# A change to a kernel

A Trainium2 kernel in raw Bass. Each change is traced through the code before it is run; then its result is given, and at the end why.

## The inputs

From the reference program:

~~~python
kernel_name = 'mk_gnn_preln_d1_gnn_r8_2c2952'
_drawn_inputs = setup_inputs
def setup_inputs(seed: int=0):
    np.random.seed(seed)
    _w = jnp.asarray
    def _rec_inputs():
        import jax
        import jax.numpy as jnp
        _gk = jax.random.key(seed)
        x = -0.0003713 + 1 * jax.random.normal(jax.random.fold_in(_gk, 1), (6250, 128), jnp.float32)
        _s = jax.random.randint(jax.random.fold_in(_gk, 2), (100000,), 0, 6250, jnp.int32)
        _d = jax.random.randint(jax.random.fold_in(_gk, 3), (100000,), 0, 6250, jnp.int32)
        _loop = jnp.arange(6250, dtype=jnp.int32)
        src = jnp.concatenate([_s, _d, _loop])
        dst = jnp.concatenate([_d, _s, _loop])
        _o = jnp.argsort(dst, stable=True)
        src = src[_o]
        dst = dst[_o]
        edge_attr_64 = -8.16379e-05 + 0.999858 * jax.random.normal(jax.random.fold_in(_gk, 12), (206250, 64), jnp.float32)
        return (x, src, dst, edge_attr_64)
    x, src, dst, edge_attr_64 = _rec_inputs()
    def _L0_gnn_setup():
        import jax, jax.numpy as jnp
        import numpy as np
        N_NODES = 12500
        N_EDGES = 200000
        NDIM_IN = 128
        EDIMS = 64
        NDIM_OUT = 128
        NUM_HEADS = 4
        HEAD_DIM = NDIM_OUT // NUM_HEADS
        key = jax.random.key(seed)
        ks = jax.random.split(key, 10)
        in_dim = NDIM_IN + EDIMS
        b1 = float(np.sqrt(6.0 / (in_dim + NDIM_OUT)))
        b2 = float(np.sqrt(6.0 / (NDIM_OUT + NDIM_OUT)))
        bav = float(np.sqrt(6.0 / (NUM_HEADS + HEAD_DIM)))
        return {'nfeats': jax.random.normal(ks[0], (N_NODES, NDIM_IN), dtype=jnp.float32), 'efeats': jax.random.normal(ks[1], (N_EDGES, EDIMS), dtype=jnp.float32), 'src': jax.random.randint(ks[2], (N_EDGES,), 0, N_NODES, dtype=jnp.int32), 'dst': jax.random.randint(ks[3], (N_EDGES,), 0, N_NODES, dtype=jnp.int32), 'W_proj_w': jax.random.uniform(ks[4], (NDIM_OUT, in_dim), jnp.float32, -b1, b1), 'W_proj_b': jnp.zeros((NDIM_OUT,), jnp.float32), 'attn_vec': jax.random.uniform(ks[5], (NUM_HEADS, HEAD_DIM), jnp.float32, -bav, bav), 'W_out_w': jax.random.uniform(ks[6], (NDIM_OUT, NDIM_OUT), jnp.float32, -b2, b2), 'W_out_b': jnp.zeros((NDIM_OUT,), jnp.float32), 'ln_gamma': jnp.ones((NDIM_OUT,), jnp.float32), 'ln_beta': jnp.zeros((NDIM_OUT,), jnp.float32)}
    _L0_gnn_all = _L0_gnn_setup()
    _L0_gnn_in = {k: v for k, v in _L0_gnn_all.items() if k in ('W_proj_w', 'W_proj_b', 'attn_vec', 'W_out_w', 'W_out_b', 'ln_gamma', 'ln_beta')}
    del _L0_gnn_all
    return {'x': x, 'src': src, 'dst': dst, 'edge_attr_64': edge_attr_64, 'L0_gnn_W_proj_w': _L0_gnn_in['W_proj_w'], 'L0_gnn_W_proj_b': _L0_gnn_in['W_proj_b'], 'L0_gnn_attn_vec': _L0_gnn_in['attn_vec'], 'L0_gnn_W_out_w': _L0_gnn_in['W_out_w'], 'L0_gnn_W_out_b': _L0_gnn_in['W_out_b'], 'L0_gnn_ln_gamma': _L0_gnn_in['ln_gamma'], 'L0_gnn_ln_beta': _L0_gnn_in['ln_beta']}
def setup_inputs(seed=0):
    import zlib
    import numpy as np
    out = dict(_drawn_inputs(seed))
    spreads = {'L0_gnn_W_proj_b': (0.0, 0.1),
     'L0_gnn_W_out_b': (0.0, 0.1),
     'L0_gnn_ln_gamma': (1.0, 0.2),
     'L0_gnn_ln_beta': (0.0, 0.1)}
    factors = {}
    for name, (base, spread) in spreads.items():
        noise = np.random.default_rng([zlib.crc32(name.encode()), seed]).standard_normal(out[name].shape)
        drawn = base * np.exp(spread * noise) if base else spread * noise
        out[name] = jnp.asarray(drawn.astype(out[name].dtype))
    for name, factor in factors.items():
        out[name] = (out[name] * factor).astype(out[name].dtype)
    return out
~~~

## The kernel

This version passes the check below. Parts that the changes do not touch are left out, as marked.

~~~python
from contextlib import ExitStack
import concourse.bass as bass
from concourse import mybir
F32 = mybir.dt.float32
I32 = mybir.dt.int32
ALU = mybir.AluOpType
ACT = mybir.ActivationFunctionType
AX_X = mybir.AxisListType.X
P = 128
N, E, D, ED = 6250, 206250, 128, 64
H, HD = 4, 32
ROW = D + H
GT = 32
Q = 8
QT = GT // Q
WIN = 20
RING = 3
NT = -(-N // P)
# ... lines 19 to 31 stand in the diff
DST_COLS = slice(P, P + GT)
SRC_COLS = slice(P + GT, P + 2 * GT)
BOUNDS = slice(P + 2 * GT, P + 4 * GT + 1)
NI = P + 4 * GT + 1
NB = 2 * GT + 1
NEG = -1e30
EPS = 1e-5
BF16 = mybir.dt.bfloat16
def build(nc, x, ints, ee, w_proj, b_proj, attn, w_out, b_out, gamma, beta, out):
    table = nc.dram_tensor("table", (NPAD, ROW), F32, kind="Internal").ap()
    o_dram = nc.dram_tensor("o_dram", (P, NPAD), F32, kind="Internal").ap()
    with ExitStack() as ctx:
        def sb(name, shape, dt=F32):
            return ctx.enter_context(nc.sbuf_tensor(name, shape, dt))
        def sem(name):
            return ctx.enter_context(nc.semaphore(name))
        rows = sb("rows", [P, RING, GT, ROW])
        ee_sb = sb("ee_sb", [P, RING, GT // 2 * P])
        ints_sb = sb("ints_sb", [P, RING, NI], I32)
        acc = sb("acc", [P, 2, NPAD])
        x_sb = sb("x_sb", [P, NG * 4, D])
        h_ring = sb("h_ring", [P, 2, 4, D])
        ht_ring = sb("ht_ring", [P, 2, 4 * D])
# ... lines 55 to 61 stand in the diff
        proj_sb = sb("proj_sb", [P, D + 2 * ED])
        wout_sb = sb("wout_sb", [P, D])
        rhs_set = sb("rhs_set", [P, ROW])
        b_col = sb("b_col", [P, 1])
        a_col = sb("a_col", [P, 1])
        b_rep = sb("b_rep", [P, P])
        w_node = sb("w_node", [P, ROW])
        w_edge = sb("w_edge", [P, ROW])
        bias_row = sb("bias_row", [P, ROW])
# ... lines 71 to 78 left out
        rstd = sb("rstd", [P, NG * 4])
        shift = sb("shift", [P, NG * 4])
        dst_s = sb("dst_s", [P, P])
        bnd_s = sb("bnd_s", [P, NB])
# ... lines 83 to 85 left out
        nb_masks = sb("nb_masks", [P, 3, NB])
        junk_bounds = sb("junk_bounds", [P, 3, NB])
        junk = sb("junk", [P, 2, P])
        local = sb("local", [P, 2])
        spread = sb("spread", [P, NB])
        full = sb("full", [P, 3])
# ... lines 92 to 96 left out
        span = sb("span", [1, RING], I32)
        dst_rel = sb("dst_rel", [P, RING, GT])
        logit = sb("logit", [P, H, GT])
        centred = sb("centred", [P, H, GT])
        ex = sb("ex", [P, RING, H, GT])
        one_hot = sb("one_hot", [P, RING, GT, WIN], BF16)
        sx = sb("sx", [P, 4, QT, H, WIN])
        sx_sum = sb("sx_sum", [P, 2, 2, H, WIN])
# ... lines 105 to 112 stand in the diff
        table_sb = rows[:, :, :, :].rearrange("p r t c -> p (r t) c")
        ps_a = ctx.enter_context(nc.psum_tensor("ps_a", [P, 2, 2, 512], F32))
        ps_c = ctx.enter_context(nc.psum_tensor("ps_c", [P, 2, 512], F32))
        ps_d = ctx.enter_context(nc.psum_tensor("ps_d", [P, 512], F32))
        ps_b = ctx.enter_context(nc.psum_tensor("ps_b", [P, 512], F32))
        e_t = ps_b[:, 0:P]
        max_back = ps_b[:, P:2 * P]
        bounds_max = ps_b[:, 2 * P:2 * P + NB]
# ... lines 121 to 124 left out
        consts_step = sem("consts_step")
        consts_done = sem("consts_done")
# ... lines 127 to 149 left out
        ints_ready = [sem(f"ints_ready{r}") for r in range(RING)]
        ee_ready = [sem(f"ee_ready{r}") for r in range(RING)]
        gathered = [[sem(f"gathered{r}_{q}") for q in range(Q)] for r in range(RING)]
        pe_group = sem("pe_group")
        dve_group = sem("dve_group")
        projected = sem("projected")
        added = sem("added")
# ... lines 157 to 164 left out
        carry_done = sem("carry_done")
# ... lines 166 to 176 left out
        sx_done = sem("sx_done")
        sum_done = sem("sum_done")
        pair_done = sem("pair_done")
        in_acc = sem("in_acc")
        rescaled = sem("rescaled")
        x_rel = sem("x_rel")
        x_hot = sem("x_hot")
        x_sx = sem("x_sx")
        x_sum = sem("x_sum")
        x_agg = sem("x_agg")
        x_drained = sem("x_drained")
# ... lines 188 to 194 stand in the diff
        z_done = sem("z_done")
        o_psum = sem("o_psum")
        o_added = sem("o_added")
        relu_done = sem("relu_done")
        f_stats = sem("f_stats")
# ... lines 200 to 204 left out
        f_gamma = sem("f_gamma")
        y_done = sem("y_done")
        y_out = sem("y_out")
        block = ctx.enter_context(nc.Block())
        def rounds(eng, body):
# ... lines 210 to 218 stand in the diff
                if g in before:
                    before[g]()
                step(g, g % 2)
            with eng.Fori(first // 2, NG // 2) as it:
                for k in range(2):
                    step(it * 2 + k, k)
            for g in range(NG - 1, NG + lag):
                step(g, g % 2)
        def there(g):
            return not isinstance(g, int) or 0 <= g < NG
        def table_psum(k):
            return ps_a[:, k, :, 0:2 * ROW]
        def turn_psum(k):
            return ps_b if k else ps_d
# ... lines 233 to 236 left out
        def _(sp):
            sp.dma_start(x_sb[:, 0:8, :], xr[:, 0:8, :]).then_inc(x_first, 16)
            sp.dma_start(bo_row[:, :], b_out.partition_broadcast(P)).then_inc(w_loaded, 16)
            sp.dma_start(ga_row[:, :], gamma.partition_broadcast(P)).then_inc(w_loaded, 16)
            sp.dma_start(be_row[:, :], beta.partition_broadcast(P)).then_inc(w_loaded, 16)
            def load(it, r, windows, after, after2):
                s = it * RING + r
                sp.wait_ge(pe_group, s + 1)
                sp.wait_ge(dve_group, s + 1)
                sp.dma_start(ints_sb[:, r, :], ints[bass.ds(s, 1)].rearrange("a p c -> (a p) c")).then_inc(ints_ready[r], 16)
                sp.dma_start(ee_sb[:, r, :], ee[bass.ds(s, 1)].rearrange("a p c -> (a p) c")).then_inc(ee_ready[r], 16)
            def store_table(g, k):
                sp.wait_ge(tb_done, g + 1)
                sp.dma_start(table[bass.ds(g * 4 * P, 4 * P), :].rearrange("(j p) c -> p j c", p=P),
                             table_sb[:, bass.ds(g * 4, 4), :]).then_inc(table_out, 16)
            node_groups(sp, store_table)
            rounds(sp, load)
            sp.wait_ge(pe_group, NS - 1 + RING)
# ... lines 255 to 260 stand in the diff
                    first = g * 4 * P
                    sp.dma_start(out[first:N, :], x_sb[0:N - first, g * 4, :]).then_inc(y_out, 16)
                else:
                    sp.dma_start(out[bass.ds(g * 4 * P, 4 * P), :].rearrange("(i p) f -> p i f", p=P),
                                 x_sb[:, bass.ds(g * 4, 4), :]).then_inc(y_out, 16)
            node_groups(sp, store_out)
            sp.wait_ge(y_out, 16 * NG)
        @block.gpsimd
        def _(pool):
            nc.gpsimd.memset(ident[:, :], 0.0).then_inc(consts_step, 1)
            nc.gpsimd.memset(head_block[:, :], 1.0).then_inc(consts_step, 1)
            nc.gpsimd.memset(ones[:, :], 1.0).then_inc(consts_done, 1)
            nc.gpsimd.memset(eps_col[:, :], EPS).then_inc(consts_done, 1)
# ... lines 274 to 290 stand in the diff
                pool.wait_ge(ht_done, g + 1)
                pool.sem_inc(passed_pool, 1)
                nc.gpsimd.tensor_copy(h_t[:, bass.ds(g * 4 * P, 4 * P)], ht_ring[:, k, :]).then_inc(ht_kept, 1)
            node_groups(pool, keep)
            def gather(it, r, windows, after, after2):
                s = it * RING + r
                pool.wait_ge(ints_ready[r], it * 16 + 16)
# ... lines 298 to 301 left out
                for q in range(windows):
                    for j in range(q * QT, q * QT + QT):
                        pool.indirect_dma_start(
                            out=rows[:, r, j, :], out_offset=None, in_=table,
                            in_offset=bass.IndirectOffsetOnAxis(
                                ap=ints_sb[:, r, P + GT + j:P + GT + j + 1], axis=0),
                        ).then_inc(gathered[r][q], 16)
            pool.wait_ge(table_out, 16 * NG)
            rounds(pool, gather)
            pool.wait_ge(pe_group, NS - 1 + RING)
            nc.gpsimd.memset(back_sel, 0.0).then_inc(sel_zero, 1)
            pool.wait_ge(sel_zero, 1)
# ... lines 314 to 321 stand in the diff
                pool.wait_ge(normed, g + 1)
                pool.sem_inc(passed_pool, 1)
                nc.gpsimd.tensor_tensor(rs, rs, ga_row[:, :].unsqueeze(1).to_broadcast([P, 4, D]),
                                        ALU.mult).then_inc(f_gamma, 1)
                pool.wait_ge(f_gamma, g + 1)
# ... lines 327 to 330 left out
        def _(act):
            act.dma_start(proj_sb[:, 0:D + ED], w_proj).then_inc(w_loaded, 16)
            act.dma_start(proj_sb[:, D + ED:D + 2 * ED], w_proj[:, D:D + ED]).then_inc(w_loaded, 16)
# ... lines 334 to 336 left out
            act.dma_start(x_sb[:, 8:NG * 4, :], xr[:, 8:NG * 4, :]).then_inc(x_rest, 16)
            act.wait_ge(consts_done, 2)
            def node_part(g, k):
# ... lines 340 to 342 left out
                if there(g - 2):
                    if not (isinstance(g, int) and g < 4):
# ... lines 345 to 348 left out
                if there(g - 1):
                    act.wait_ge(ln_done, g)
                    for j in range(4):
                        i = (g - 1) * 4 + j
                        last = nc.scalar.activation(h_ring[:, 1 - k, j, :], tile(x_sb, i), ACT.Relu,
                                                    bias=shift[:, bass.ds(i, 1)], scale=rstd[:, bass.ds(i, 1)])
                    last.then_inc(h_done, 1)
            node_groups(act, node_part, lag=2)
            act.wait_ge(tb_psum, NG)
            def bring_back(g, k):
                act.wait_ge(ht_kept, NG)
                if not (isinstance(g, int) and g < 2):
                    act.wait_ge(o_pre_psum, g - 1)
                nc.scalar.copy(ht_ring[:, k, :], h_t[:, bass.ds(g * 4 * P, 4 * P)]).then_inc(ht_again, 1)
            node_groups(act, bring_back)
# ... lines 364 to 370 stand in the diff
                nc.scalar.activation(decay[:, :], decay_log[:, :], ACT.Exp).then_inc(decay_done, 1)
                act.wait_ge(centred_done, s + 1)
                nc.scalar.activation(ex[:, r, :, :], centred[:, :, :], ACT.Exp).then_inc(ex_done, 1)
            exps(0, 0, Q)
            def group(it, r, windows, after, after2):
                if after:
                    exps(it * RING + r + 1, (r + 1) % RING, after)
            rounds(act, group)
            def final_part(g, k):
# ... lines 380 to 386 left out
                if there(g - 3):
                    act.wait_ge(f_ln, g - 2)
                    for j in range(4):
                        i = (g - 3) * 4 + j
                        last = nc.scalar.activation(tile(res, i), tile(res, i), ACT.Identity,
                                                    bias=shift[:, bass.ds(i, 1)], scale=rstd[:, bass.ds(i, 1)])
                    last.then_inc(normed, 1)
            node_groups(act, final_part, lag=3)
        @block.tensor
        def _(pe):
            pe.sem_inc(pe_group, RING)
            pe.sem_inc(pair_done, 2)
            def weights():
                pe.wait_ge(set_ready, 3)
                nc.tensor.matmul(ps_a[:, 0, 0, 0:ROW], proj_sb[:, 0:D], rhs_set[:, :], start=True, stop=True).then_inc(set_mm, 1)
                nc.tensor.matmul(ps_a[:, 0, 1, 0:ROW], proj_sb[:, D:D + 2 * ED], rhs_set[:, :], start=True, stop=True).then_inc(set_mm, 1)
                nc.tensor.matmul(ps_a[:, 1, 0, 0:ROW], b_rep[:, :], rhs_set[:, :], start=True, stop=True).then_inc(set_mm, 1)
                nc.tensor.matmul(ps_a[:, 1, 1, 0:D], wout_sb[:, :], ident[:, :], start=True, stop=True).then_inc(set_mm, 1)
            def node_part(g, k):
                if there(g - 2):
                    pe.wait_ge(ht_done, g - 1)
                    if not (isinstance(g, int) and g < 4):
                        pe.wait_ge(tb_done, g - 3)
                    for j in range(4):
                        last = nc.tensor.matmul(table_psum(k)[:, j // 2, (j % 2) * ROW:(j % 2 + 1) * ROW],
                                                ht_ring[:, k, j * P:(j + 1) * P], w_node[:, :], start=True, stop=True)
                    last.then_inc(tb_psum, 1)
                if there(g - 1):
                    pe.wait_ge(h_done, g)
                    if not (isinstance(g, int) and g < 3):
                        pe.wait_ge(ht_done, g - 2)
                    for j in range(4):
                        last = nc.tensor.transpose(turn_psum(1 - k)[:, j * P:(j + 1) * P], h_ring[:, 1 - k, j, :], ident[:, :])
                    last.then_inc(ht_psum, 1)
            node_groups(pe, node_part, lag=2, before={1: weights, 2: lambda: pe.wait_ge(weights_done, 4)})
            def pre_output(g, k):
                pe.wait_ge(ht_again, g + 1)
                if not (isinstance(g, int) and g < 2):
                    pe.wait_ge(o_pre, g - 1)
                for j in range(4):
                    last = nc.tensor.matmul(ps_c[:, k, j * P:(j + 1) * P], ht_ring[:, k, j * P:(j + 1) * P],
                                            w_out_t[:, :], start=True, stop=True)
                last.then_inc(o_pre_psum, 1)
            node_groups(pe, pre_output)
            pe.wait_ge(o_pre, NG)
            pe.wait_ge(tb_done, NG)
            def project(n, q, r, it):
                if q == 0:
                    pe.wait_ge(ee_ready[r], it * 16 + 16)
                if not (isinstance(n, int) and n < 2):
                    pe.wait_ge(added, n - 1)
                for j in (0, 2, 1, 3):
                    half = j // 2
                    t = q * 2 + j % 2
                    last = nc.tensor.matmul(ps_a[:, q % 2, half, (j % 2) * ROW:(j % 2 + 1) * ROW],
                                            ee_sb[half * ED:(half + 1) * ED, r, t * P:(t + 1) * P],
                                            w_edge[half * ED:(half + 1) * ED, :], start=True, stop=True)
                last.then_inc(projected, 1)
            for q in range(Q):
                project(q, q, 0, 0)
            passes = pe.alloc_register("pe_passes")
            pe.reg_mov(passes, 0)
            def turn_logits(s):
                pe.wait_ge(packed, s + 1)
                nc.tensor.transpose(e_t, logit[:, :, :].rearrange("p h j -> p (h j)"), ident[:, :]).then_inc(e_turned, 1)
            def spread_bounds(s):
                pe.wait_ge(spread_done, s + 1)
                nc.tensor.matmul(bounds_max, head_block[:, :], spread[:, :], start=True, stop=True).then_inc(bounds_done, 1)
# ... lines 455 to 457 left out
            turn_logits(0)
            spread_bounds(0)
            turn_maxima(0)
            project(Q, 0, 1, 0)
            project(Q + 1, 1, 1, 0)
            def group(it, r, windows, after, after2):
                s = it * RING + r
                r1, it1 = (r + 1) % RING, it + (r + 1) // RING
# ... lines 466 to 473 stand in the diff
                        pe.wait_ge(in_acc, n + 2)
                    window(r, q, q % 4, (q // 2) % 2)
# ... lines 476 to 491 stand in the diff
                        for q in range(Q):
                            pe.wait_ge(x_sum, done * Q + q + 1)
                            window(r, q, q % 2, 0)
                            window_den(q, 1, 0).then_inc(x_agg, 1)
                        pe.reg_add(passes, passes, 1)
                pe.drain().then_inc(pe_group, 1)
            def window(r, q, k, bank):
                first = (q % 2) * H * WIN
                for j in range(QT):
                    nc.tensor.matmul(ps_c[:, bank, first:first + H * WIN], rows[:, r, q * QT + j, 0:D],
                                     sx[:, k, j, :, :].rearrange("p h n -> p (h n)"), start=j == 0, stop=j == QT - 1)
            def window_den(q, count, bank):
                first = (2 + q % 2) * H * WIN
                return nc.tensor.matmul(ps_c[:, bank, first:first + count * H * WIN], ones[:, :],
# ... lines 506 to 531 stand in the diff
                    pe.wait_ge(z_done, g)
                    if g >= 3:
                        pe.wait_ge(o_added, g - 2)
                    for j in range(4):
                        last = nc.tensor.matmul(ps_a[:, k, 0, j * P:(j + 1) * P], z_buf[:, k, j * P:(j + 1) * P],
                                                w_out_t[:, :], start=True, stop=True)
                    last.then_inc(o_psum, 1)
            for g in range(NG + 1):
                out_part(g)
        @block.vector
        def _(dve):
            v = nc.vector
            def hold(what, value):
                dve.wait_ge(what, value)
                dve.sem_inc(passed, 1)
            dve.sem_inc(dve_group, RING)
            dve.sem_inc(in_acc, 4)
# ... lines 549 to 555 stand in the diff
                v.tensor_scalar(rhs_set[:, D:ROW], head_block[:, :].rearrange("p (h d) -> p h d", h=H)[:, :, 0],
                                a_col[:, 0:1], None, ALU.mult).then_inc(set_ready, 1)
                v.tensor_scalar(b_rep[:, :], ones[:, :], b_col[:, 0:1], None, ALU.mult).then_inc(set_ready, 1)
                v.tensor_reduce(diag[:, :], ident[:, :].rearrange("p (h k) -> p k h", h=H), AX_X, ALU.add).then_inc(set_step, 1)
                dve.wait_ge(set_mm, 4)
                v.tensor_copy(w_node[:, :], ps_a[:, 0, 0, 0:ROW]).then_inc(weights_done, 1)
                v.tensor_copy(w_edge[:, :], ps_a[:, 0, 1, 0:ROW]).then_inc(weights_done, 1)
                v.tensor_copy(bias_row[:, :], ps_a[:, 1, 0, 0:ROW]).then_inc(weights_done, 1)
                v.tensor_copy(w_out_t[:, :], ps_a[:, 1, 1, 0:D]).then_inc(weights_done, 1)
                hold(weights_done, 4)
            def moments(src, g, k, stats_sem, mv_sem):
                for j in range(4):
                    v.bn_stats(stats[:, k, j, :], tile(src, g * 4 + j)).then_inc(stats_sem, 1)
# ... lines 569 to 571 left out
            def scale_shift(g, k, std_sem, rstd_sem, ln_sem):
                dve.wait_ge(std_sem, g + 1)
                v.reciprocal(rstd[:, bass.ds(g * 4, 4)], std4[:, k, :]).then_inc(rstd_sem, 1)
                dve.wait_ge(rstd_sem, g + 1)
                v.scalar_tensor_tensor(out=shift[:, bass.ds(g * 4, 4)], in0=mv4[:, k, :, 0], scalar=-1.0,
                                       in1=rstd[:, bass.ds(g * 4, 4)], op0=ALU.mult, op1=ALU.mult).then_inc(ln_sem, 1)
            def node_part(g, k):
                if there(g):
                    moments(x_sb, g, k, stats_done, mv4_done)
                if there(g - 3):
                    dve.wait_ge(tb_psum, g - 2)
                    v.tensor_tensor(table_sb[:, bass.ds((g - 3) * 4, 4), :].rearrange("p (a b) c -> p a (b c)", a=2),
                                    table_psum(1 - k),
                                    bias_row[:, :].unsqueeze(1).to_broadcast([P, 4, ROW]).rearrange("p (a b) c -> p a b c", a=2),
# ... lines 586 to 591 left out
            node_groups(dve, node_part, lag=3, before={1: weights, 2: wait_rest})
# ... lines 593 to 597 left out
            dve.wait_ge(table_out, 16 * NG)
            node_groups(dve, pre_output)
            dve.wait_ge(ht_again, NG)
            v.memset(acc[:, :, :], 0.0).then_inc(acc_zero, 1)
            v.tensor_tensor(x_sb[:, :, :], x_sb[:, :, :], be_row[:, :].unsqueeze(1).to_broadcast([P, NG * 4, D]),
# ... lines 603 to 605 left out
            def add_rows(n, q, r, it):
                dve.wait_ge(projected, n + 1)
                dve.wait_ge(gathered[r][q], it * 16 * QT + 16 * QT)
                g = rows[:, r, q * QT:(q + 1) * QT, :].rearrange("p (a b) c -> p a (b c)", a=2)
                v.tensor_tensor(g, g, ps_a[:, q % 2, :, 0:2 * ROW], ALU.add).then_inc(added, 1)
            for q in range(Q):
                add_rows(q, q, 0, 0)
# ... lines 613 to 615 left out
            def make_hot(r, done):
                v.tensor_tensor(one_hot[:, r, :, :], iota_f[:, :].unsqueeze(1).to_broadcast([P, GT, WIN]),
                                dst_rel[:, r, :].unsqueeze(2).to_broadcast([P, GT, WIN]), ALU.is_equal).then_inc(done, 1)
            def make_sx(r, q, k, done):
                v.tensor_tensor(sx[:, k, :, :, :],
                                one_hot[:, r, q * QT:(q + 1) * QT, :].unsqueeze(2).to_broadcast([P, QT, H, WIN]),
                                ex[:, r, :, q * QT:(q + 1) * QT].rearrange("p h t -> p t h").unsqueeze(3).to_broadcast([P, QT, H, WIN]),
                                ALU.mult).then_inc(done, 1)
# ... lines 624 to 626 left out
            def drain(k, node, done):
                for h in range(H):
                    mine = slice(h * HD, (h + 1) * HD)
                    first = (k % 2) * H * WIN + h * WIN
                    a = acc[mine, :, bass.ds(node, WIN)]
                    last = v.tensor_tensor(a, a, ps_c[mine, k // 2, 0:4 * H * WIN].rearrange(
                        "p (a b) -> p a b", a=2)[:, :, first:first + WIN], ALU.add)
                last.then_inc(done, 1)
            def first_node(r, q):
                base = P + 2 * GT + q * 2 * QT
                return dve.value_load(ints_sb[0:1, r, base:base + 1], min_val=0, max_val=PAD_DST)
            def add_windows(s, r, first, last):
# ... lines 639 to 646 stand in the diff
            def prepare(s, it, r, windows):
                iv = ints_sb[:, r, :]
                dve.wait_ge(ints_ready[r], it * 16 + 16)
                v.tensor_scalar(dst_s[:, :], iv[:, DST_ROWS], 1e30, None, ALU.mult).then_inc(scaled, 1)
                v.tensor_scalar(bnd_s[:, :], iv[:, BOUNDS], 1e30, None, ALU.mult).then_inc(scaled, 1)
                tile_bounds = iv[:, BOUNDS][:, 0:2 * GT].rearrange("p (q c) -> p q c", q=Q)
                v.tensor_tensor(spans[0:1, :], tile_bounds[0:1, :, 2 * QT - 1], tile_bounds[0:1, :, 0],
                                ALU.subtract).then_inc(spans_done, 1)
                v.tensor_tensor(dst_rel[:, r, :].rearrange("p (q t) -> p q t", q=Q),
                                iv[:, DST_COLS].rearrange("p (q t) -> p q t", q=Q),
                                tile_bounds[:, :, 0:1].to_broadcast([P, Q, QT]), ALU.subtract).then_inc(rel_done, 1)
                dve.wait_ge(scaled, s * 2 + 2)
                v.tensor_tensor(new_seg[:, 1:P], dst_s[:, 0:P - 1], dst_s[:, 1:P], ALU.subtract).then_inc(masked, 1)
                v.tensor_scalar(not_first[:, :], dst_s[:, :], dst_s[:, 0:1], NEG, ALU.not_equal, ALU.mult).then_inc(masked, 1)
                v.tensor_scalar(not_last[:, :], dst_s[:, :], dst_s[:, P - 1:P], NEG, ALU.not_equal, ALU.mult).then_inc(masked, 1)
                for m, node in enumerate((dst_s[:, 0:1], dst_s[:, P - 1:P], bnd_s[:, NB - 1:NB])):
                    v.tensor_scalar(nb_masks[:, m, :], bnd_s[:, :], node, NEG, ALU.not_equal, ALU.mult).then_inc(masked, 1)
# ... lines 664 to 668 left out
            def local_maxima(s):
                dve.wait_ge(masked, s * 6 + 6)
                hold(e_turned, s + 1)
                for m, mask in enumerate((not_first, not_last)):
                    v.tensor_tensor_reduce(junk[:, m, :], e_t, mask[:, :], 1.0, 0.0, ALU.add, ALU.max,
                                           local[:, m:m + 1]).then_inc(local_done, 1)
                dve.wait_ge(local_done, s * 2 + 2)
# ... lines 676 to 689 stand in the diff
                                     ALU.add, ALU.max).then_inc(max_done, 1)
            def centre(s):
# ... lines 692 to 744 stand in the diff
                        dve.wait_ge(x_hot, done + 1)
                        for q in range(Q):
                            make_sx(r, q, q % 2, x_sx)
                            dve.wait_ge(x_sx, done * Q + q + 1)
                            sum_sx(q % 2, x_sum)
                            node = first_node(r, q)
                            dve.wait_ge(x_agg, done * Q + q + 1)
                            dve.reg_alu(at, node + off, NPAD - WIN, ALU.min)
                            drain(q % 2, dve.snap(at, min_val=0, max_val=NPAD - WIN), x_drained)
# ... lines 754 to 770 stand in the diff
                if there(g):
                    cols = bass.ds(g * 4 * P, 4 * P)
                    dve.wait_ge(rec_psum, g + 1)
                    if not (isinstance(g, int) and g < 2):
                        dve.wait_ge(o_psum, g - 1)
                    v.tensor_tensor(z_buf[:, k, :], acc[:, 0, cols], ps_a[:, k, 1, :], ALU.mult).then_inc(z_done, 1)
# ... lines 777 to 784 left out
                if there(g - 3):
                    scale_shift(g - 3, 1 - k, f_std, f_rstd, f_ln)
            node_groups(dve, final_part, lag=3)
def kernel(x, src, dst, edge_attr_64, L0_gnn_W_proj_w, L0_gnn_W_proj_b, L0_gnn_attn_vec, L0_gnn_W_out_w,
           L0_gnn_W_out_b, L0_gnn_ln_gamma, L0_gnn_ln_beta):
# ... lines 790 to 804 stand in the diff
        dst_t.transpose(0, 2, 1),
# ... lines 806 to 815 stand in the diff
    arrays = {
        "x_in": x_p, "ints_in": ints, "ee_in": ee_t, "w_proj_in": L0_gnn_W_proj_w, "b_proj_in": L0_gnn_W_proj_b,
        "attn_in": L0_gnn_attn_vec, "w_out_in": L0_gnn_W_out_w, "b_out_in": L0_gnn_W_out_b,
        "gamma_in": L0_gnn_ln_gamma, "beta_in": L0_gnn_ln_beta,
    }
    arrays = {k: np.ascontiguousarray(a) for k, a in arrays.items()}
    nc = bacc.Bacc("TRN2", target_bir_lowering=False, num_devices=1)
    args = [nc.dram_tensor(k, a.shape, mybir.dt.from_np(a.dtype), kind="ExternalInput").ap() for k, a in arrays.items()]
# ... lines 824 to 826 left out
~~~

## The check

Each version is built for the chip and then run in the instruction-level simulator with its race detector on. The run must end, and the outputs must be finite and agree with the reference within bounds. A version can fail by a data race, a semaphore race, a deadlock, NaN or inf, wrong values, a read of memory that it has not written, or a refusal by the build. The simulator fills memory that was never written with NaN and refuses most reads of bytes that still belong to an earlier tile.

## Change 1, to the kernel above

~~~diff
--- before.py
+++ after.py
@@ -19,13 +19,14 @@
 NG = -(-NT // 4)
 NPAD = NG * 4 * P
 DC = 2 * P
-HALF = (NG + 1) // 2
-CH = HALF * 4 * P // DC
+CH = NPAD // DC
 TILES = -(-E // P)
 NS = -(-TILES // GT)
 assert NS % RING == 0 and H * GT == P and Q * QT == GT and NG % 2 == 1
 LOOPS = NS // RING - 1
-Q_LAST = -(-(TILES - (NS - 1) * GT) // QT)
+Q_PREV = Q // 2
+Q_LAST = -(-TILES // QT) - (NS - 2) * Q - Q_PREV
+assert Q_PREV % 4 == 0 and 2 <= Q_LAST <= Q
 PAD_DST = N
 LEAD_DST = N + 1
 DST_ROWS = slice(0, P)
@@ -55,7 +56,6 @@
         ident = sb("ident", [P, P])
         head_block = sb("head_block", [P, P])
         ones = sb("ones", [P, P])
-        head_pick = sb("head_pick", [P, 2 * H * (CH - 1) + H])
         diag = sb("diag", [P, GT])
         iota_i = sb("iota_i", [P, WIN], I32)
         iota_f = sb("iota_f", [P, WIN])
@@ -105,8 +105,8 @@
         rows_flat = rows[:, :, :, :].rearrange("p r t c -> p (r t c)")
         o_back = rows_flat[:, 0:NPAD]
         z_buf = rows_flat[:, NPAD:NPAD + 2 * 4 * P].rearrange("p (k c) -> p k c", k=2)
-        recip = rows_flat[0:H * CH, 2 * GT * ROW:2 * GT * ROW + 2 * DC].rearrange("p (a c) -> p a c", a=2)
-        back_sel = ee_sb[0:H * CH, 0, 0:CH * P]
+        recip = rows_flat[0:H * CH, 2 * GT * ROW:2 * GT * ROW + DC]
+        back_sel = ee_sb[:, :, :].rearrange("p r c -> p (r c)")[0:H * CH, 0:CH * P]
         o_sb = rows_flat[:, RING * GT * ROW - NPAD:RING * GT * ROW]
         res = acc[:, 1, :].rearrange("p (i c) -> p i c", c=D)
         h_t = acc[:, 0, :]
@@ -188,7 +188,7 @@
         o_again = sem("o_again")
         sel_zero = sem("sel_zero")
         sel_done = sem("sel_done")
-        den_psum = sem("den_psum")
+        den_rows = sem("den_rows")
         den_safe = sem("den_safe")
         recip_done = sem("recip_done")
         rec_psum = sem("rec_psum")
@@ -210,9 +210,11 @@
             with eng.Fori(0, LOOPS) as it:
                 for r in range(RING):
                     body(it, r, Q, Q, Q)
-            body(LOOPS, 0, Q, Q, Q_LAST)
-            body(LOOPS, 1, Q, Q_LAST, 0)
+            body(LOOPS, 0, Q, Q_PREV, Q_LAST)
+            body(LOOPS, 1, Q_PREV, Q_LAST, 0)
             body(LOOPS, 2, Q_LAST, 0, 0)
+        def windows_before(s):
+            return s * Q if not isinstance(s, int) or s < NS - 1 else (NS - 2) * Q + Q_PREV
         def node_groups(eng, step, lag=0, before={}):
             first = 4 if lag else 2
             for g in range(first):
@@ -255,6 +257,11 @@
             sp.wait_ge(dve_group, NS - 1 + RING)
             sp.wait_ge(o_out, 16)
             sp.dma_start(o_back, o_dram).then_inc(o_again, 16)
+            sp.wait_ge(in_acc, windows_before(NS - 1) + Q_LAST + 4)
+            sp.wait_ge(dve_group, NS + RING)
+            for h in range(H):
+                sp.dma_start(recip[h * CH:(h + 1) * CH, :],
+                             acc[h * HD:h * HD + 1, 1, :].rearrange("p (c n) -> p c n", c=CH)).then_inc(den_rows, 16)
             def store_out(g, k):
                 sp.wait_ge(y_done, g + 1)
                 if isinstance(g, int) and g == NG - 1:
@@ -274,17 +281,13 @@
             nc.gpsimd.iota(iota_i[:, :], [[1, WIN]], base=0, channel_multiplier=0).then_inc(consts_done, 1)
             nc.gpsimd.memset(new_seg[:, :], 0.0).then_inc(consts_done, 1)
             nc.gpsimd.memset(spread[:, :], 0.0).then_inc(consts_done, 1)
-            nc.gpsimd.memset(head_pick[:, :], 0.0).then_inc(consts_step, 1)
-            pool.wait_ge(consts_step, 3)
+            pool.wait_ge(consts_step, 2)
             nc.gpsimd.affine_select(out=ident[:, :], in_=ident[:, :], compare_op=ALU.not_equal, fill=1.0, base=0,
                                     pattern=[[-1, P]], channel_multiplier=1).then_inc(consts_done, 1)
             hb = head_block[:, :].rearrange("p (h d) -> p h d", h=H)
             nc.gpsimd.affine_select(out=hb, in_=hb, compare_op=ALU.is_ge, fill=0.0, base=0,
                                     pattern=[[-HD, H], [0, HD]], channel_multiplier=1).then_inc(consts_step, 1)
-            mid = head_pick[:, H * (CH - 1):H * CH]
-            nc.gpsimd.affine_select(out=mid, in_=mid, compare_op=ALU.not_equal, fill=1.0, base=0,
-                                    pattern=[[-HD, H]], channel_multiplier=1).then_inc(consts_done, 1)
-            pool.wait_ge(consts_step, 4)
+            pool.wait_ge(consts_step, 3)
             nc.gpsimd.affine_select(out=hb, in_=hb, compare_op=ALU.is_ge, fill=0.0, base=HD - 1,
                                     pattern=[[HD, H], [0, HD]], channel_multiplier=-1).then_inc(consts_done, 1)
             def keep(g, k):
@@ -314,8 +317,8 @@
             bs = back_sel.rearrange("m (c f) -> m c f", c=CH)
             for h in range(H):
                 nc.gpsimd.affine_select(out=bs[:, :, h * HD:(h + 1) * HD], in_=bs[:, :, h * HD:(h + 1) * HD],
-                                        compare_op=ALU.not_equal, fill=1.0, base=-h,
-                                        pattern=[[-H, CH], [0, HD]], channel_multiplier=1).then_inc(sel_done, 1)
+                                        compare_op=ALU.not_equal, fill=1.0, base=-h * CH,
+                                        pattern=[[-1, CH], [0, HD]], channel_multiplier=1).then_inc(sel_done, 1)
             def finish(g, k):
                 xs = x_sb[:, bass.ds(g * 4, 4), :]
                 rs = res[:, bass.ds(g * 4, 4), :]
@@ -364,7 +367,7 @@
             act.wait_ge(o_pre, NG)
             act.dma_start(o_dram, o_sb).then_inc(o_out, 16)
             def exps(s, r, windows):
-                act.wait_ge(added, s * Q + windows)
+                act.wait_ge(added, windows_before(s) + windows)
                 nc.scalar.copy(logit[:, :, :], rows[:, r, :, D:ROW].rearrange("p j h -> p h j")).then_inc(packed, 1)
                 act.wait_ge(decay_in, s + 1)
                 act.wait_ge(rescaled, s + 1)
@@ -466,8 +469,8 @@
                 r2, it2 = (r + 2) % RING, it + (r + 2) // RING
                 pe.wait_ge(span_done, s + 1)
                 for q in range(windows):
-                    n = s * Q + q
-                    if q == windows - 1 and after:
+                    n = windows_before(s) + q
+                    if q == Q - 1 and after:
                         turn_logits(s + 1)
                     pe.wait_ge(sum_done, n + 2)
                     if q % 2 == 0:
@@ -476,16 +479,20 @@
                     if q % 2 or q == windows - 1:
                         window_den(q - q % 2, 1 + q % 2, (q // 2) % 2).then_inc(pair_done, 1)
                     if q + 2 < after:
-                        project((s + 1) * Q + q + 2, q + 2, r1, it1)
+                        project(windows_before(s + 1) + q + 2, q + 2, r1, it1)
+                for q in range(windows + 2, after):
+                    project(windows_before(s + 1) + q, q, r1, it1)
+                if windows < Q and after:
+                    turn_logits(s + 1)
                 if after:
                     spread_bounds(s + 1)
                 if after2:
-                    project((s + 2) * Q, 0, r2, it2)
+                    project(windows_before(s + 2), 0, r2, it2)
                 width = pe.value_load(span[0:1, r:r + 1], min_val=0, max_val=NPAD)
                 if after:
                     turn_maxima(s + 1)
                 if after2:
-                    project((s + 2) * Q + 1, 1, r2, it2)
+                    project(windows_before(s + 2) + 1, 1, r2, it2)
                 with pe.If(width >= WIN):
                     with pe.Fori(WIN, width + 1, WIN):
                         done = pe.snap(passes, min_val=0, max_val=NS * NPAD)
@@ -506,26 +513,16 @@
                                         sx_sum[:, bank, q % 2:q % 2 + count, :, :].rearrange("p w h n -> p (w h n)"),
                                         start=True, stop=True)
             rounds(pe, group)
-            pe.wait_ge(in_acc, (NS - 1) * Q + Q_LAST + 4)
-            pe.wait_ge(dve_group, NS + RING)
-            for half, bank in enumerate((ps_d, ps_b)):
-                chunks = range(half * CH, min(half * CH + CH, NPAD // DC))
-                for c in chunks:
-                    first = H * (CH - 1 - c % CH)
-                    last = nc.tensor.matmul(bank[0:H * CH, 0:DC], head_pick[:, first:first + H * CH],
-                                            acc[:, 1, c * DC:(c + 1) * DC], start=c == chunks[0], stop=c == chunks[-1])
-                last.then_inc(den_psum, 1)
+            pe.wait_ge(recip_done, 1)
             pe.wait_ge(sel_done, H)
             def out_part(g):
                 if g < NG:
-                    half = g // HALF
-                    pe.wait_ge(recip_done, half + 1)
                     if g >= 2:
                         pe.wait_ge(z_done, g - 1)
-                    for j in range(2):
-                        c = 2 * (g - half * HALF) + j
+                    for j in range(4 * P // DC):
+                        c = g * (4 * P // DC) + j
                         last = nc.tensor.matmul(ps_a[:, g % 2, 1, j * DC:(j + 1) * DC], back_sel[:, c * P:(c + 1) * P],
-                                                recip[:, half, :], start=True, stop=True)
+                                                recip, start=True, stop=True)
                     last.then_inc(rec_psum, 1)
                 if g >= 1:
                     k = (g - 1) % 2
@@ -549,7 +546,7 @@
             dve.sem_inc(sum_done, 1)
             dve.sem_inc(rescaled, 1)
             def weights():
-                dve.wait_ge(consts_done, 8)
+                dve.wait_ge(consts_done, 7)
                 dve.wait_ge(w_loaded, 16 * 8)
                 v.tensor_copy(iota_f[:, :], iota_i[:, :]).then_inc(set_step, 1)
                 v.tensor_copy(rhs_set[:, 0:D], ident[:, :]).then_inc(set_ready, 1)
@@ -639,8 +636,8 @@
                 for q in range(first, last):
                     node = first_node(r, q)
                     if q % 2 == 0:
-                        dve.wait_ge(pair_done, s * (Q // 2) + q // 2 + 3)
-                    dve.wait_ge(in_acc, s * Q + q + 4)
+                        dve.wait_ge(pair_done, windows_before(s) // 2 + q // 2 + 3)
+                    dve.wait_ge(in_acc, windows_before(s) + q + 4)
                     if q == 0:
                         dve.wait_ge(rescaled, s + 2)
                     drain(q % 4, node, in_acc)
@@ -676,14 +673,14 @@
                 v.tensor_tensor(spread[:, 0:2 * GT].rearrange("p (t m) -> p t m", m=2),
                                 diag[:, :].unsqueeze(2).to_broadcast([P, GT, 2]),
                                 local[:, :].unsqueeze(1).to_broadcast([P, GT, 2]), ALU.mult).then_inc(spread_done, 1)
-            def segment_maxima(s):
+            def segment_maxima(s, windows):
                 hold(bounds_done, s + 1)
                 for m in range(3):
                     v.tensor_tensor_reduce(junk_bounds[:, m, :], bounds_max, nb_masks[:, m, :], 1.0, 0.0, ALU.add, ALU.max,
                                            full[:, m:m + 1]).then_inc(full_done, 1)
                 hold(full_done, s * 3 + 3)
                 v.tensor_tensor_scan(fwd[:, :], new_seg[:, 0:P], e_t, full[:, 0:1], ALU.add, ALU.max).then_inc(fwd_done, 1)
-                v.tensor_tensor(spread[:, NB - 1:NB], full[:, 1:2], diag[:, GT - 1:GT], ALU.mult).then_inc(carry_done, 1)
+                v.tensor_tensor(spread[:, NB - 1:NB], full[:, 1:2], diag[:, windows * QT - 1:windows * QT], ALU.mult).then_inc(carry_done, 1)
                 v.tensor_tensor(decay_log[:, :], bounds_max[:, NB - 1:NB], full[:, 2:3], ALU.subtract).then_inc(decay_in, 1)
                 dve.wait_ge(fwd_done, s + 1)
                 v.tensor_tensor_scan(seg_max[:, ::-1], new_seg[:, 1:P + 1][:, ::-1], fwd[:, ::-1], full[:, 1:2],
@@ -692,53 +689,61 @@
                 dve.wait_ge(max_turned, s + 1)
                 v.tensor_tensor(centred[:, :, :], logit[:, :, :], max_back.rearrange("p (h j) -> p h j", h=H),
                                 ALU.subtract).then_inc(centred_done, 1)
-            def spread_ex(s, r, q, after, r1, it1):
+            def spread_ex(s, r, q):
                 if q % 2 == 0:
-                    dve.wait_ge(pair_done, s * (Q // 2) + q // 2 + 1)
+                    dve.wait_ge(pair_done, windows_before(s) // 2 + q // 2 + 1)
                 make_sx(r, q, q % 4, sx_done)
-                dve.wait_ge(sx_done, s * Q + q + 1)
+                dve.wait_ge(sx_done, windows_before(s) + q + 1)
                 sum_sx(q % 4, sum_done)
-                for w in {Q - 2: (Q - 2, Q - 1), Q - 1: ()}.get(q, (q,)):
-                    if w < after:
-                        add_rows((s + 1) * Q + w, w, r1, it1)
-            def start_group(s, it, r, after):
+            def next_rows(s, it, r, windows):
+                for q in windows:
+                    add_rows(windows_before(s + 1) + q, q, (r + 1) % RING, it + (r + 1) // RING)
+            def start_group(s, it, r, after, before=0):
                 dve.wait_ge(ex_done, s + 1)
                 dve.wait_ge(hot_done, s + 1)
                 for q in range(2):
-                    spread_ex(s, r, q, after, (r + 1) % RING, it + (r + 1) // RING)
-                if not isinstance(s, int) or s > 0:
-                    add_windows(s - 1, (r - 1) % RING, Q - 2, Q)
+                    spread_ex(s, r, q)
+                    if after:
+                        next_rows(s, it, r, [q])
+                if before:
+                    add_windows(s - 1, (r - 1) % RING, before - 2, before)
                 node = dve.value_load(ints_sb[0:1, r, NI - 1:NI], min_val=0, max_val=LEAD_DST)
                 dve.wait_ge(decay_done, s + 1)
-                dve.wait_ge(in_acc, s * Q + 4)
+                dve.wait_ge(in_acc, windows_before(s) + 4)
                 carried = acc[:, :, bass.ds(node, 1)]
                 v.tensor_scalar(carried, carried, decay[:, 0:1], None, ALU.mult).then_inc(rescaled, 1)
             prepare(0, 0, 0, Q)
             local_maxima(0)
-            segment_maxima(0)
+            segment_maxima(0, Q)
             centre(0)
             start_group(0, 0, 0, Q)
             def group(it, r, windows, after, after2):
                 s = it * RING + r
                 r1, it1 = (r + 1) % RING, it + (r + 1) // RING
                 for q in range(2, windows):
-                    spread_ex(s, r, q, after, r1, it1)
+                    spread_ex(s, r, q)
+                    if q < min(after, windows - 2):
+                        next_rows(s, it, r, [q])
+                    elif q == windows - 2 and windows == Q:
+                        next_rows(s, it, r, range(q, after))
                     if q == 2 and after:
                         prepare(s + 1, it1, r1, after)
                     if q % 2:
                         add_windows(s, r, q - 3, q - 1)
+                if windows < Q:
+                    next_rows(s, it, r, range(windows - 2, after))
                 if after:
                     local_maxima(s + 1)
-                    segment_maxima(s + 1)
+                    segment_maxima(s + 1, after)
                 else:
-                    add_windows(s, r, 0, windows)
+                    add_windows(s, r, (windows - 3) // 2 * 2, windows)
                 width = dve.value_load(span[0:1, r:r + 1], min_val=0, max_val=NPAD)
                 if after:
                     centre(s + 1)
                 with dve.If(width >= WIN):
                     with dve.Fori(WIN, width + 1, WIN) as off:
                         done = dve.snap(passes, min_val=0, max_val=NS * NPAD)
-                        dve.wait_ge(in_acc, s * Q + (Q - 2 if after else windows) + 4)
+                        dve.wait_ge(in_acc, windows_before(s) + (windows - 2 if after else windows) + 4)
                         v.tensor_scalar(dst_rel[:, r, :], dst_rel[:, r, :], -float(WIN), None, ALU.add).then_inc(x_rel, 1)
                         dve.wait_ge(x_rel, done + 1)
                         make_hot(r, x_hot)
@@ -754,17 +759,13 @@
                             dve.wait_ge(x_drained, done * Q + q + 1)
                         dve.reg_add(passes, passes, 1)
                 if after:
-                    start_group(s + 1, it1, r1, after2)
+                    start_group(s + 1, it1, r1, after2, windows)
                 dve.drain().then_inc(dve_group, 1)
             rounds(dve, group)
-            def reciprocals(half):
-                dve.wait_ge(den_psum, half + 1)
-                v.tensor_scalar(recip[:, half, :], (ps_d, ps_b)[half][0:H * CH, 0:DC], 1e-30, None,
-                                ALU.max).then_inc(den_safe, 1)
-                dve.wait_ge(den_safe, half + 1)
-                v.reciprocal(recip[:, half, :], recip[:, half, :]).then_inc(recip_done, 1)
-            reciprocals(0)
-            reciprocals(1)
+            dve.wait_ge(den_rows, 16 * H)
+            v.tensor_scalar(recip, recip, 1e-30, None, ALU.max).then_inc(den_safe, 1)
+            dve.wait_ge(den_safe, 1)
+            v.reciprocal(recip, recip).then_inc(recip_done, 1)
             dve.wait_ge(o_again, 16)
             dve.wait_ge(x_beta, 1)
             def final_part(g, k):
@@ -790,15 +791,17 @@
     import numpy as np
     import concourse.bacc as bacc
     from concourse.bass_utils import run_bass_kernel_spmd
-    edges = NS * GT * P
-    src, dst = np.asarray(src), np.asarray(dst)
-    src_p = np.zeros(edges, src.dtype)
-    src_p[:E] = src
-    dst_p = np.full(edges, PAD_DST, dst.dtype)
-    dst_p[:E] = dst
-    src_t = src_p.reshape(NS, GT, P)
-    dst_t = dst_p.reshape(NS, GT, P)
-    before = np.concatenate([np.full(1, LEAD_DST, dst.dtype), dst_t[:-1, -1, -1]])
+    def by_group(a, fill):
+        a = np.asarray(a)
+        full, short = (NS - 2) * GT * P, Q_PREV * QT * P
+        groups = np.full((NS, GT * P) + a.shape[1:], fill, a.dtype)
+        groups[:NS - 2] = a[:full].reshape(groups[:NS - 2].shape)
+        groups[NS - 2, :short] = a[full:full + short]
+        groups[NS - 1, :E - full - short] = a[full + short:]
+        return groups
+    src_t = by_group(src, 0).reshape(NS, GT, P)
+    dst_t = by_group(dst, PAD_DST).reshape(NS, GT, P)
+    before = np.concatenate([np.full(1, LEAD_DST, dst_t.dtype), dst_t[:NS - 2, -1, -1], dst_t[NS - 2, Q_PREV * QT - 1, -1:]])
     bounds = np.concatenate([dst_t[:, :, [0, P - 1]].reshape(NS, 2 * GT), before[:, None]], axis=1)
     ints = np.concatenate([
         np.tile(dst_t, (1, H, 1)),
@@ -806,10 +809,7 @@
         src_t.transpose(0, 2, 1),
         np.broadcast_to(bounds[:, None, :], (NS, P, NB)),
     ], axis=2)
-    ee = np.asarray(edge_attr_64)
-    ee_p = np.zeros((edges, ED), ee.dtype)
-    ee_p[:E] = ee
-    ee_t = ee_p.reshape(NS, Q, 2, QT // 2 * P, ED).transpose(0, 2, 4, 1, 3).reshape(NS, P, GT // 2 * P)
+    ee_t = by_group(edge_attr_64, 0).reshape(NS, Q, 2, QT // 2 * P, ED).transpose(0, 2, 4, 1, 3).reshape(NS, P, GT // 2 * P)
     x = np.asarray(x)
     x_p = np.zeros((NPAD, D), x.dtype)
     x_p[:N] = x
~~~

### Trace

1. Diff, in order.
 - Constants: `HALF` goes, `CH = NPAD // DC`, new `Q_PREV` and `Q_LAST`.
 - `head_pick` goes; `recip` becomes [H*CH, DC]; `back_sel` spans flattened `ee_sb`.
 - `den_psum` becomes `den_rows`.
 - `rounds` tail and `windows_before` change.
 - SP: four DMAs from `acc` to `recip`.
 - Pool: constants recounted, selector pattern changed.
 - ACT: `exps` wait.
 - PE: window indices, extra projects, `turn_logits` position, output matmuls.
 - DVE: constant count, `pair_done`/`in_acc` indices, carry column, `spread_ex` split into `next_rows`, tail adds, reciprocals.
 - Host: `by_group`, `before`, `ee_t`.

2. Numbers. NT=49, NG=13, NPAD=6656, CH=26, H*CH=104. TILES=1612, NS=51, LOOPS=16. Q_PREV=4; Q_LAST=403-392-4=7; both asserts hold. Groups 0..48 have 8 windows, group 49 has 4, group 50 has 7. `windows_before` gives 384, 392, 396 for 48, 49, 50; the total is 403. The loop covers s=0..47, where s+2 reaches at most 49, so the symbolic `s * Q` is right.

3. Host. full=200704, short=2048, leaving 3498 edges, within 7*512=3584. `before` has 1+49+1=51 entries; the last is `dst_t[49, 15, -1]`, the last real node. Reshapes keep the old order.

4. Constants. `consts_step`: two memsets, then the first head_block select makes 3, which the second select waits for. `consts_done`: ones, eps, iota, new_seg, spread, ident, hb = 7, which DVE waits for. Closed.

5. Ordinary group (8, 8). DVE adds next rows 0,1 in `start_group`, 2..5 one at a time, and 6,7 at q=6. PE calls `turn_logits` at q=7; projects 6,7 were issued at q=4,5. In_acc at PE q=6 needs windows 0..3 drained, done at DVE q=5. Closed.

6. Group 48 (8, 4, 7). Group 47 already projected 392, 393, and `start_group(48)` adds them since `after2` is merely truthy there. PE projects 394, 395 at q=0,1; DVE adds them at q=2,3, and `range(6, 4)` is empty. ACT waits `added` 392+4=396, reached. PE then projects 396 (needs added 395) and 397 (needs 396): both met. No cycle.

7. Group 49 (4, 7, 0): can PE and DVE wait on each other?
 - `start_group(49)` adds 396, 397.
 - PE q=0 projects 398 (needs added 397); q=1 signals its pair, then projects 399 (needs 398).
 - PE q=2 needs in_acc 396, already there from group 48 and the initial 4. It then wants project 400, needing added 399.
 - DVE must add 398 first. It does q=2, q=3, then `add_windows(49, r, 0, 2)` needs pair_done 196+3=199=2+197, signalled at PE q=1. Then `next_rows(range(2, 7))` starts; 398 and 399 are already projected.
 - PE proceeds with 400, 401, and 402 from `range(6, 7)`; each waits for an add DVE makes in turn. Added reaches 403=396+7, so ACT packs, and `turn_logits(50)` after the projects is released.
 The deadlock suspicion closes.

8. Ring reuse at the short group. Its two pairs use sx 0..3 and banks 0,1. `start_group(50)` waits pair_done 198+1=199, so sx 0,1 are free. `add_windows(49, 1, 2, 4)` waits 196+1+3=200=2+198: both pairs. PE group 50, q=0 needs in_acc 398, meaning bank 0 drained. An extra pass in group 49 waits in_acc 392+2+4=398 and uses bank 0 while bank 1 stays pending. Closed.

9. Group 50 (7, 0, 0). DVE drains 0,1 at q=3 and 2,3 at q=5. The tail starts at (7-3)//2*2=4 and drains 4..6. PE q=6 needs in_acc 404, that is 400 drains, supplied at q=5. The last pair waits 198+3+3=204=2+202, where 202=196+2+4. The extra pass waits 396+7+4=407=4+403. Closed.

10. Ungathered windows. Group 49's windows 4..7 keep group 46's finite rows. Their dst is PAD_DST=6250, distinct from any real node, so their maxima stay in the padding segment. In an extra pass dst_rel is -20 and below, the one-hot is zero, and zero times a finite ex and row adds nothing. Group 50's window 7 is alike, holding group 47. Is the carry affected? `diag[:, windows * QT - 1:windows * QT]` selects column 15 for group 49, the tile that `before[50]` names. Closed.

11. `back_sel` is 26*128=3328 elements of 6144, reaching ee slots 0 and 1 (up to 4096). Pool memsets it after pe_group 53, groups 0..49 done. Group 49's projects ran earlier and group 50 reads slot 2 only. Closed.

12. `recip` lies at 8448..8704 of `rows_flat`, ring slot 2; `o_back` ends at 6656 and `z_buf` at 7680. SP writes it after in_acc 407 and dve_group 54=3+51. By then all slot-2 products have been drained, and the DVE `drain()` covers the last `acc` write and any extra pass. ACT's read of slot 2 preceded `ex_done`.

13. The four DMAs read partitions 0, 32, 64, 96 of `acc[:, 1, :]`, with later dims stepping inside one partition, as the Trainium skill's SBUF page on dim 0 requires. Targets are rows h*26..h*26+25 and fill all 104. DVE waits 64, the full total of four increments of 16, so no partial landing passes (the skill's DMA page on increments of 16). The source is [1, 26, 256] against a [26, 256] destination: element counts agree and the unit dim is trivial. Whether the builder insists on equal rank is not shown; this remains a risk.

14. Selector: -h*26 + p - c is zero at p=h*26+c, filling head h's 32 columns. Row h*26+c of `recip` holds nodes c*256 onward; the matmul with c=2g+j lands at columns g*512+j*256. K=104, output 256 fp32 in half a bank. Two `start=True` matmuls share a bank with disjoint columns and no accumulation, so cleared bits harm nothing (the skill's PSUM page).

15. Removed PE waits: `recip_done` follows den_rows, which follows dve_group 54, so `ps_a` and `acc` remain ordered. `max` and `reciprocal` are separated by `den_safe`. Later writes to `res` by DVE follow the den_rows wait.

16. `windows_before(s) // 2` divides a symbolic loop value where the old code multiplied by Q//2. For every loop s the value is exact. Builder support for that operator is not shown, a second small build risk.

17. No data or ordering fault was found. The riskiest new access is the SP write of `recip` over ring slot 2, closed by `sp.wait_ge(dve_group, NS + RING)` and `dve.wait_ge(den_rows, 16 * H)`. Forecast: it passes, with the remaining doubt on the build.

Verdict before the run: it passes the check (chance of passing: 80 in 100).

### Result

The version passed the check.

## Why change 1 passed

A near version deadlocked:

~~~text
DeadlockException: Deadlock detected!
simulate(): machine quiescent with 44 timeline(s) still parked — deadlock:
  core 0 I-1259: parked on SemWait { wait: SyncWait { sync_type: semaphore, id: 162, ant_name: Some("added"), wait_mode: sem_ge_imm, wait_value: Some(403), wait_reg: None }, receive_overhead_ns: 8 }
  core 0 I-172: parked on SemWait { wait: SyncWait { sync_type: semaphore, id: 159, ant_name: Some("pe_group"), wait_mode: sem_ge_imm, wait_value: Some(53), wait_reg: None }, receive_overhead_ns: 0 }
[cut]
~~~

From that version to this one (the hunks that bear on the fault; one other is left out):

~~~diff
--- before.py
+++ after.py
@@ -471,5 +471,5 @@
                 for q in range(windows):
                     n = windows_before(s) + q
-                    if q == windows - 1 and after:
+                    if q == Q - 1 and after:
                         turn_logits(s + 1)
                     pe.wait_ge(sum_done, n + 2)
@@ -481,4 +481,8 @@
                     if q + 2 < after:
                         project(windows_before(s + 1) + q + 2, q + 2, r1, it1)
+                for q in range(windows + 2, after):
+                    project(windows_before(s + 1) + q, q, r1, it1)
+                if windows < Q and after:
+                    turn_logits(s + 1)
                 if after:
                     spread_bounds(s + 1)
@@ -692,12 +696,14 @@
                 dve.wait_ge(sx_done, windows_before(s) + q + 1)
                 sum_sx(q % 4, sum_done)
-                for w in {Q - 2: (Q - 2, Q - 1), Q - 1: ()}.get(q, (q,)):
-                    if w < after:
-                        add_rows(windows_before(s + 1) + w, w, r1, it1)
+            def next_rows(s, it, r, windows):
+                for q in windows:
+                    add_rows(windows_before(s + 1) + q, q, (r + 1) % RING, it + (r + 1) // RING)
             def start_group(s, it, r, after, before=0):
                 dve.wait_ge(ex_done, s + 1)
                 dve.wait_ge(hot_done, s + 1)
                 for q in range(2):
-                    spread_ex(s, r, q, after, (r + 1) % RING, it + (r + 1) // RING)
+                    spread_ex(s, r, q)
+                    if after:
+                        next_rows(s, it, r, [q])
                 if before:
                     add_windows(s - 1, (r - 1) % RING, before - 2, before)
@@ -716,9 +722,15 @@
                 r1, it1 = (r + 1) % RING, it + (r + 1) // RING
                 for q in range(2, windows):
-                    spread_ex(s, r, q, after, r1, it1)
+                    spread_ex(s, r, q)
+                    if q < min(after, windows - 2):
+                        next_rows(s, it, r, [q])
+                    elif q == windows - 2 and windows == Q:
+                        next_rows(s, it, r, range(q, after))
                     if q == 2 and after:
                         prepare(s + 1, it1, r1, after)
                     if q % 2:
                         add_windows(s, r, q - 3, q - 1)
+                if windows < Q:
+                    next_rows(s, it, r, range(windows - 2, after))
                 if after:
                     local_maxima(s + 1)
~~~

The place most easily broken is group 49, which has 4 windows while group 50 has 7. The work for group 50's rows is spread over group 49's windows, so it must be finished outside that loop.

On PE, `project(windows_before(s + 1) + q + 2, ...)` reaches only 401 at q=3. `for q in range(windows + 2, after):` issues 402, and only then does `if windows < Q and after:` call `turn_logits(50)`. On DVE, `start_group` adds rows 396 and 397, and `next_rows(s, it, r, range(windows - 2, after))` adds 398 to 402. That brings `added` to 403, which ACT needs before it packs the logits.

The near version had the `q + 2` project but lacked the `range(windows + 2, after)` loop, the later `turn_logits` call and `next_rows`. Its `spread_ex` added one row per window of group 49, up to 399, so `added` stopped at 400. That is why I-1259 is parked on `added` 403. PE called `turn_logits(50)` at q=3, before projecting 401, and waits for a pack that never comes. I-172 waits for `pe_group` 53 = 3 + 50, so group 49 never finished on PE. The entries for PE and DVE are cut, so their exact stops are likely, not shown.

The rule comes from the code and the message: a count waited for must be reached by increments that do not themselves depend on the waiter.

On a chip. No chip run of this version is shown, and a pass in the simulator leaves that open.

The trace in hindsight. The forecast was right. Step 7 decided it: it followed 398 to 402 through PE and DVE and reached 403, the very value on which the near version parked. Step 6 did the same for group 48, reaching 396. Step 17 names the `recip` DMA as the riskiest new access, though the near failure lay in the schedule that step 7 closed.

The pass settles, for the build and simulator, the doubts of step 13 on the DMA's rank and step 16 on dividing a symbolic group number. Step 15's remark on later `res` writes by DVE rests partly on left-out lines of the final part.

To carry over. When a software-pipelined group is made shorter than the one after it, count the next group's projections and additions against the total its consumer waits for, and check that none of them stands behind an instruction waiting for that consumer.
